# A change to a kernel

A Trainium2 kernel in raw Bass. Each change is traced through the code before it is run; then its result is given, and at the end why.

## The inputs

From the reference program:

~~~python
kernel_name = 'mk_adaln_attn_ffn_d1_seqx_r4_2db937'
~~~

The reference program's inputs, by name, type and shape:

~~~text
x: float32 [32, 64, 1024]
cond_128: float32 [32, 128]
fside_S_0: float32 [64]
L0_cond_W0: float32 [128, 128]
L0_cond_b0: float32 [128]
L0_cond_W1: float32 [128, 128]
L0_cond_b1: float32 [128]
L0_cond_W2: float32 [128, 8]
L0_cond_b2: float32 [8]
L0_cond_weight: float32 [8, 64, 64, 1]
L0_cond_bias_k: float32 [8, 64]
L0_attn_w_attn: float32 [3072, 1024]
L0_attn_w_proj: float32 [1024, 1024]
L0_attn_adapter_wte: float32 [10, 1024]
L0_attn_gating: float32 [1]
L0_cond2_weight: float32 [64, 16, 9]
L0_cond2_c_weight: float32 [64, 128]
L0_ffn_W_base: float32 [1024, 1024]
L0_ffn_b_base: float32 [1024]
L0_ffn_W_router: float32 [8, 1024]
L0_ffn_A: float32 [8, 16, 1024]
L0_ffn_B: float32 [8, 1024, 16]
~~~

## The kernel

This version passes the check below. Parts that the changes do not touch are left out, as marked.

~~~python
from contextlib import ExitStack
import numpy as np
import concourse.bass as bass
from concourse import mybir
F32 = mybir.dt.float32
F32R = mybir.dt.float32r
U32 = mybir.dt.uint32
ALU = mybir.AluOpType
ACT = mybir.ActivationFunctionType
AX = mybir.AxisListType.X
ds = bass.ds
P = 128
NB, NC, L = 32, 64, 1024
TOK = NB * NC
HD = 32
GH = P // HD
NG = L // P
UT = 512
NU = TOK // UT
UB = UT // NC
UP = UB // 2
KC = L // P
NP = NB // 2
NA = 10
NE, RANK = 8, 16
NM = 8
OB = NC * NM // P
TAPS, CG = 9, 16
PH = 8
CONV = NC // CG
NF = L + NE * RANK + NE
SCALE = 1.0 / float(np.sqrt(HD))
ASCALE = 1.0 / float(np.sqrt(L))
LORA_SCALE = 32 / RANK
HALF_SWAP = [(i + HD // 2) % HD for i in range(HD)]
Q_, K_, V_ = 0, 1, 2
MLP_COLS = (NB, P, 1, P, 1, NM, NC)
MIX_COLS = (OB * NC, OB, P // NM)
DMA_RING = 1024
def wait(eng, sem, value):
    if not isinstance(value, int) or value > 0:
        eng.wait_ge(sem, value)
def split_passes(hi_l, lo_l, hi_r, lo_r):
    return ((hi_l, hi_r), (hi_l, lo_r), (lo_l, hi_r))
class Space:
    def __init__(self, nc, prefix, at):
        self.nc, self.prefix, self.at = nc, prefix, at
    def take(self, name, shape, dt=F32):
        t = self.nc.alloc_sbuf_tensor_at(f"{self.prefix}_{name}", shape, dt, offset=self.at)
        self.at += -(-int(np.prod(shape[1:])) * 4 // 32) * 32
        return t
def split_columns(t, widths):
    ends = np.cumsum(widths)
    return [t[:, int(e - w):int(e)] for w, e in zip(widths, ends)]
def mixing(nc, ctx, d, psum, z, z_f, ctx_dram, first_weights, at):
    wst, whi, wlo, whi_f, w_in, w_hi, w_lo = first_weights
    NX = UP
    DC = 3
    bank = [psum[:, 512 * i:512 * (i + 1)] for i in range(8)]
    sb = Space(nc, "m", at).take
    def sem(name):
        return ctx.enter_context(nc.semaphore(name))
# ... lines 63 to 106 left out
    NCONST = 4
    zbank = [bank[6 - 2 * j:8 - 2 * j] for j in range(NX)]
    agg_psum, aggb_psum = bank[2:4], bank[0:2]
    def turns(eng, turn, between=None):
        turn(0)
        if between:
            between()
        for it in range(1, NP // NX):
            turn(it)
# ... lines 116 to 133 left out
    def tensor(pe):
        pe.wait_ge(mlp_in, 16)
        pe.matmul(bank[0][:, 0:NB], w0, condT, start=True, stop=True).then_inc(mlp_mm, 1)
        pe.matmul(bank[1][0:NB, 2 * NB:2 * NB + NC], condT, cwT, start=True, stop=True).then_inc(ctx_mm, 1)
        pe.wait_ge(mlp_act, 1)
        pe.matmul(bank[0][:, 64:64 + NB], w1, h0[:], start=True, stop=True).then_inc(mlp_mm, 1)
        pe.wait_ge(mlp_act, 2)
        pe.wait_ge(consts, 16 * NCONST)
        pe.wait_ge(ones_set, 1)
        pe.matmul(bank[0][0:NB, 128:128 + NM], h1[:], w2, start=True, stop=False)
        pe.matmul(bank[0][0:NB, 128:128 + NM], ones[0:1, 0:NB], b2[:], start=False, stop=True).then_inc(mlp_mm, 1)
        pe.wait_ge(soft, 5)
        pe.matmul(bank[1][:, 0:NB], att_wide[:].rearrange("b o k -> b (o k)"), ident[:], start=True, stop=True
                  ).then_inc(att_turned, 1)
        pe.wait_ge(att_spread, 1)
        for n in range(OB):
# ... lines 150 to 153 left out
            if n % 2:
                mm.then_inc(agg_mm, 1)
        pe.wait_ge(bias_wide, 1)
        for n in range(OB):
            wait(pe, aggb_copied[n % 2], n // 2)
            pe.matmul(aggb_psum[n % 2][:], biask_wide[:, n, :], att_sel[:].rearrange("p b o i -> p (b o i)"),
                      start=True, stop=True).then_inc(aggb_mm, 1)
        pe.wait_ge(agg_copied, 4)
        def turn(it):
            for j in range(NX):
# ... lines 164 to 168 left out
                for c in range(KC):
                    mm = pe.matmul(zbank[j][c // 4][:, (c % 4) * P:(c % 4 + 1) * P],
                                   xbuf[j][:, c * P:(c + 1) * P],
                                   aggT[:, ds(it * NX + j, 1), :, :].rearrange("p a b o -> p (a b o)"),
                                   start=True, stop=True)
                mm.then_inc(z_mm[j], 1)
        turns(pe, turn)
    def z_place(z, it, j, part, c0, c1):
        return z[:, ds(it, 1), part, c0:c1, j * P:(j + 1) * P].rearrange("p a c t -> p (a c) t")
    def agg_copy(copy, q, b):
        return copy(aggT[NC * b:NC * (b + 1), :, b, 32 * q:32 * q + 32].rearrange("p b o -> p o b"),
                    agg_psum[q][NC * b:NC * (b + 1), :].rearrange("p (o b) -> p o b", b=NP))
    def bias_copy(copy, n):
        o = P // NM
        return copy(aggb[:].rearrange("p (i b o) -> p b o i", b=2, o=NC)[:, :, n * o:(n + 1) * o, :],
                    aggb_psum[n % 2][:].rearrange("p (b o i) -> p b o i", b=2, i=NP))
    def scalar(act):
# ... lines 186 to 192 left out
        for b in range(2):
            agg_copy(lambda o, i: act.activation(o, i, ACT.Copy), 0, b).then_inc(agg_copied, 1)
        for n in range(1, OB, 2):
            act.wait_ge(aggb_mm, n + 1)
            bias_copy(lambda o, i: act.activation(o, i, ACT.Copy), n).then_inc(aggb_copied[1], 1)
        def split_weights():
            act.wait_ge(w_in, 16)
            for x in (K_, Q_, V_):
                act.activation(whi[:, :, x, :], wst[:, :, x, :], ACT.Copy).then_inc(w_hi[x], 1)
        def turn(it):
            for j in range(NX):
                act.wait_ge(z_sum[j], it + 1)
                act.activation(z_place(z, it, j, 0, 0, KC), zt[j][:], ACT.Copy).then_inc(z_hi[j], 1)
        turns(act, turn, split_weights)
    def z_lo(eng, it, j, c0, c1):
        return eng.tensor_tensor(z_place(z, it, j, 1, c0, c1), zt[j][:, c0:c1, :], z_place(z_f, it, j, 0, c0, c1),
                                 ALU.subtract)
    def gpsimd(pool):
        pool.memset(aggT[:], 0.0).then_inc(cleared, 1)
        def turn(it):
            for j in range(NX):
                pool.wait_ge(z_hi[j], it + 1)
                z_lo(pool, it, j, DC, KC).then_inc(z_lo_pool[j], 1)
        turns(pool, turn)
    def vector(dve):
# ... lines 218 to 221 left out
        dve.wait_ge(ctx_mm, 1)
        dve.tensor_tensor(ctx_bias[:], bank[1][0:NB, 2 * NB:2 * NB + NC], fside[:], ALU.add).then_inc(ctx_set, 1)
        dve.wait_ge(mlp_mm, 3)
        dve.reduce_max(stat[:, 0:1], bank[0][0:NB, 128:128 + NM], AX).then_inc(soft, 1)
# ... lines 226 to 249 left out
        def split_weights(names):
            for x in names:
                dve.wait_ge(w_hi[x], 1)
                dve.tensor_tensor(wlo[:, :, x, :], wst[:, :, x, :], whi_f[:, :, x, :], ALU.subtract
                                  ).then_inc(w_lo[x], 1)
        def make_lo(it, j):
            dve.wait_ge(z_hi[j], it + 1)
            z_lo(dve, it, j, 0, DC).then_inc(z_lo_dve[j], 1)
# ... lines 258 to 277 left out
def program(nc, d, psum, z, zbase, y_dram, x1_dram, ctx_dram, weights, out):
    wst, whi, wlo, whi_f, w_in, w_hi, w_lo = weights
    bank = [psum[:, 512 * i:512 * (i + 1)] for i in range(8)]
    with ExitStack() as ctx:
        def sem(name):
            return ctx.enter_context(nc.semaphore(name))
        Z = 2 * KC * UT * 4
# ... lines 285 to 306 left out
        both = Space(nc, "", adapters.at)
# ... lines 308 to 325 left out
        vbd = sb("vbd", [P, UP, 2, 2, 2 * HD])
        prob = [sb(f"prob{t}", [P, 8, NC]) for t in range(2)]
        pT = [sb(f"pT{t}", [P, UP, P]) for t in range(2)]
# ... lines 329 to 342 left out
        ysb = sb("ysb", [P, UT])
# ... lines 344 to 363 left out
        NST = 3
        wf_raw = [raw0[:], raw1[:], raw2[:]]
        PL = 5
        WF_DVE = (2, 5, 7)
        bS, bPT, bY, bAD, bQ, bK, bV = bank[0:2], bank[2], bank[3], bank[4], bank[5], bank[6], bank[7]
        AKT, AVS = 2 * P, 3 * P
        AR = GH * NA
        bF, bC, bP, bT = psum[:, 0:3 * 512], psum[:, 3 * 512:5 * 512], psum[:, 5 * 512:7 * 512], psum[:, 7 * 512:8 * 512]
        CW = 388
        cuts = [(512 * i, CW * i, min(CW * (i + 1), NF)) for i in range(3)]
        HID = 512 * 2 + L - 2 * CW
# ... lines 375 to 378 left out
        mm_done = {Q_: sem("a_q_mm"), K_: sem("a_k_mm"), V_: sem("a_v_mm")}
        turned = {Q_: sem("a_q_turned"), K_: sem("a_k_turned")}
        rotated = {Q_: sem("a_q_rotated"), K_: sem("a_k_rotated")}
        rot_step = sem("a_rot_step")
        kbd_set = sem("a_kbd_set")
# ... lines 384 to 401 left out
        ainv = sem("a_ainv")
        agated = sem("a_agated")
        aprobs = sem("a_aprobs")
        a_tr = sem("a_a_tr")
        aT_copied = sem("a_aT_copied")
        akv_mm = sem("a_akv_mm")
        akv_copied = sem("a_akv_copied")
        avs_set = sem("a_avs_set")
        avh_set = sem("a_avh_set")
        aweighted = sem("a_aweighted")
        aprob_hi = sem("a_aprob_hi")
        ak_tr = sem("a_ak_tr")
        akbd_set = sem("a_akbd_set")
        avbd_set = sem("a_avbd_set")
        y_mm = sem("a_y_mm")
        y_copied = sem("a_y_copied")
        y_out = sem("a_y_out")
        NCONST, NCLEAR, NFCONST = 10, 5, 3
        fconsts = sem("f_consts")
        edges = sem("f_edges")
        wp_in = sem("f_wp_in")
        wp_hi = sem("f_wp_hi")
        wp_lo_pool = sem("f_wp_lo_pool")
        wp_lo_dve = sem("f_wp_lo_dve")
        wf_in = [sem(f"f_wf_in{i}") for i in range(NST)]
        wf_hi_set = sem("f_wf_hi")
        wf_lo_pool = sem("f_wf_lo_pool")
        wf_lo_dve = sem("f_wf_lo_dve")
        ctxb_in = sem("f_ctxb_in")
        y_in = sem("f_y_in")
        y_hi = sem("f_y_hi")
# ... lines 433 to 460 left out
            nc, ctx, d, psum, z, z[:, :, :, :, :].bitcast(F32), ctx_dram, weights, adapters_at)
        mix_sync, mix_gpsimd, mix_tensor, mix_scalar, mix_vector = parts
        def wait_z(eng, units):
            eng.wait_ge(z_lo_pool[UP - 1], units)
            eng.wait_ge(z_lo_dve[UP - 1], units)
        block = ctx.enter_context(nc.Block())
        def first(g, u):
            return isinstance(g, int) and g == 0 and u == 0
        def last(g):
            return isinstance(g, int) and g == NG - 1
        def refill(g, u):
            return u == NU - 1 and not last(g)
        def wf_lo_count(i):
            made = [k for k in range(i + 1) if (k in WF_DVE) == (i in WF_DVE)]
            return (wf_lo_dve if i in WF_DVE else wf_lo_pool), len(made)
        @block.sync
        def _(sp):
            mix_sync(sp)
            wait_z(sp, NU)
            for dst, src in ((wte, "wteT"), (cosT, "cos"), (sinT, "sin"), (mask, "mask"), (ident, "ident"),
                             (gate, "gate"), (asel, "asel"), (amask, "amask"), (afold, "afold"), (alow, "alow")):
                sp.dma_start(dst[:], d[src]).then_inc(consts, 16)
            for dst, src in ((iota, "iota"), (loraB, "loraB"), (toep, "toep")):
                sp.dma_start(dst[:], d[src]).then_inc(fconsts, 16)
            def store_y(g, u):
                sp.wait_ge(y_copied, NU * g + u + 1)
                sp.dma_start(y_dram[u * UP:(u + 1) * UP, :, ds(g, 1), :].rearrange("i p a t -> p i (a t)"),
                             ysb[:].rearrange("p (i t) -> p i t", i=UP)).then_inc(y_out, 16)
            def load_wf(i):
                if i >= NST:
                    sp.wait_ge(*wf_lo_count(i - NST))
                sp.dma_start(wf_raw[i % NST], d["wffnT"][i]).then_inc(wf_in[i % NST], 16)
            def load_y(p):
                wait(sp, y_lo, p)
                sp.dma_start(yst[:], y_dram[ds(p, 1)].rearrange("a p k t -> p (a k) t")).then_inc(y_in, 16)
            def load_x(p):
                wait(sp, x1_set, p)
                sp.dma_start(xt[:], d["x"][ds(p * 2, 2)].rearrange("b c l -> (b c) l")).then_inc(x_in, 16)
            def early(u):
                if u == 1:
                    sp.wait_ge(mm_done[V_], NU * (NG - 1) + 1)
                    for c in range(KC):
                        sp.dma_start(wp_raw[:, c, :], d["wprojT"][c]).then_inc(wp_in, 16)
                if u == NU - 1:
                    sp.wait_ge(wp_lo_pool, PL)
                    sp.wait_ge(y_out, 16 * (NU * (NG - 1) + 1))
                    load_y(0)
                    load_x(0)
                    sp.wait_ge(wp_lo_dve, KC - PL)
                    load_wf(0)
            def unit_step(g, u):
                if last(g):
                    early(u)
                if not first(g, u):
                    store_y(*((g, u - 1) if u else (g - 1, NU - 1)))
                if u == 2 and not last(g):
                    for x in (Q_, K_, V_):
                        sp.wait_ge(w_lo[x], g + 1)
                    sp.dma_start(wst[:], d["wqkvT"][ds(g + 1, 1)].rearrange("a p k x c -> p (a k) x c")
                                 ).then_inc(w_in, 16)
            def put_aside(p):
                sp.wait_ge(x1_set, p + 1)
                sp.dma_start(x1_dram[ds(p, 1)].rearrange("a t l -> (a t) l"), x1[:]).then_inc(x1_out, 16)
            def spread(p):
                sp.wait_ge(x1_out, 16 * (p + 1))
                wait(sp, conv_mm, 2 * p)
                for f in range(PH):
                    q, u = (f - TAPS // 2) % PH, int(f < TAPS // 2)
                    sp.dma_start(x8[CG * f:CG * (f + 1), :, u:u + L // PH],
                                 x1_dram[ds(p, 1)].rearrange("a (g c) (q m) -> (a c) g q m", c=CG, q=PH)[:, :, q, :]
                                 ).then_inc(x8_in, 16)
            def store_out(p):
                sp.wait_ge(out_set, p + 1)
                sp.dma_start(out[ds(p * 2, 2)].rearrange("b c l -> (b c) l"), osb[:]).then_inc(stored, 16)
            for n in range(NG * NU):
                unit_step(n // NU, n % NU)
            sp.wait_ge(scores, 2 * NG * NU)
            sp.wait_ge(ascores, NG * NU)
            for i in range(1, NST + 1):
                load_wf(i)
# ... lines 541 to 550 left out
            load_x(1)
            sp.wait_ge(y_out, 16 * NG * NU)
            sp.dma_start(bbase[:], d["bbase"]).then_inc(bbase_in, 16)
            load_y(2)
            put_aside(1)
            spread(1)
            def pair_step(p, ahead):
                if ahead >= 2:
                    load_x(p + 2)
                if ahead >= 3:
                    load_y(p + 3)
                store_out(p)
                if ahead >= 2:
                    put_aside(p + 2)
                    spread(p + 2)
# ... lines 566 to 569 left out
        def _(pool):
            mix_gpsimd(pool)
            wait_z(pool, NU)
            for t in (kbd, vbd, akbd):
                pool.memset(t[:], 0.0).then_inc(cleared, 1)
            for t in (wte2, aprob):
                pool.memset(t[:].bitcast(F32), 0.0).then_inc(cleared, 1)
            pool.wait_ge(mm_done[V_], NU * NG - 1)
            for c in range(PL):
                pool.wait_ge(wp_hi, c + 1)
                pool.tensor_tensor(wplo[:, c, :], wp_raw[:, c, :], wphi[:, c, :].bitcast(F32), ALU.subtract
                                   ).then_inc(wp_lo_pool, 1)
            for i in range(KC):
                if i not in WF_DVE:
                    pool.wait_ge(wf_hi_set, i + 1)
                    pool.tensor_tensor(wflo[:, i, :], wf_raw[i % NST], wfhi[:, i, :].bitcast(F32), ALU.subtract
                                       ).then_inc(wf_lo_pool, 1)
            pool.wait_ge(fconsts, 16 * NFCONST)
            def add_bias(p):
                pool.wait_ge(x1_set, p + 1)
                wait(pool, out_set, p)
                pool.tensor_tensor(x1b[:].rearrange("p (m q) -> p q m", q=PH), x1[:].rearrange("p (q m) -> p q m", q=PH),
                                   bbase[:].rearrange("p (m q) -> p q m", q=PH), ALU.add).then_inc(x1b_set, 1)
            def pair_step(p, ahead):
                if ahead >= 1:
                    add_bias(p + 1)
            pool.wait_ge(wf_lo_pool, KC - len(WF_DVE))
            pool.wait_ge(bbase_in, 16)
            add_bias(0)
            for p in range(NP):
                pair_step(p, min(3, NP - 1 - p))
        @block.tensor
        def _(pe):
            mix_tensor(pe)
            def attend_scores(m, groups):
                pe.wait_ge(rotated[Q_], m + 1)
                pe.wait_ge(kbd_set, m + 1)
                wait(pe, aT_copied, m)
                wait(pe, pT_copied, 2 * m)
                wait(pe, ashifted, m)
                pe.wait_ge(akbd_set, groups)
                pe.wait_ge(avs_set, groups)
                for i in range(UP):
                    for b in range(2):
                        mm = pe.matmul(bAD[NC * b:NC * (b + 1), i * GH * NA:(i + 1) * GH * NA],
                                       qr[:, (2 * i + b) * NC:(2 * i + b + 1) * NC],
                                       akbd[:].rearrange("p h a -> p (h a)"), start=True, stop=True)
                mm.then_inc(ascores, 1)
                for s in range(UP):
                    for b in range(2):
                        for t in range(2):
                            heads = slice(2 * HD * t, 2 * HD * (t + 1))
                            mm = pe.matmul(bS[t][NC * b:NC * b + NC, s * 2 * NC:(s + 1) * 2 * NC],
                                           qr[heads, (2 * s + b) * NC:(2 * s + b + 1) * NC],
                                           kbd[heads, 2 * s + b, :, :].rearrange("p h k -> p (h k)"),
                                           start=True, stop=True)
                            if s == UP - 1 and b == 1:
                                mm.then_inc(scores, 1)
            def attend_transposes(m):
                pe.wait_ge(aprobs, m + 1)
                for i in range(UP):
                    tr = pe.transpose(bS[0][:, i * P:(i + 1) * P], aprob[:, i, :].bitcast(F32),
                                      ident[:])
                tr.then_inc(a_tr, 1)
                wait(pe, pT_copied, 2 * m)
                for t, dst in ((0, bPT), (1, bS[1])):
                    pe.wait_ge(probs, 2 * m + t + 1)
                    for j in range(4):
                        tr = pe.transpose(dst[:, j * P:(j + 1) * P],
                                          prob[t][:, 2 * j:2 * j + 2, :].rearrange("p h k -> p (h k)"), ident[:])
                    tr.then_inc(p_tr, 1)
            def attend_values(m, groups):
                pe.wait_ge(aT_copied, m + 1)
                pe.wait_ge(avbd_set, groups)
                wait(pe, y_copied, m)
                pe.matmul(bY[:], avbd[:], aT[:], start=True, stop=True)
                pe.wait_ge(vbd_set, m + 1)
                pe.wait_ge(pT_copied, 2 * m + 2)
                for s in range(UP):
                    for b in range(2):
                        for hp in range(2):
                            mm = pe.matmul(bY[2 * HD * hp:2 * HD * (hp + 1), (2 * s + b) * NC:(2 * s + b + 1) * NC],
                                           vbd[:, s, b, hp, :], pT[hp][:, s, NC * b:NC * b + NC],
                                           start=False, stop=True, skip_group_check=True)
                mm.then_inc(y_mm, 1)
            def turn_adapter(g):
                pe.wait_ge(akv_copied, g + 1)
                pe.matmul(bAD[:, AVS:AVS + P], asel[:], akv[:, P:2 * P], start=True, stop=True)
                pe.matmul(bAD[:, AKT:AKT + NA], akv[:, 0:P], afold[:], start=True, stop=True).then_inc(ak_tr, 1)
            def project_qkv(x, dst, g, u):
                pe.wait_ge(w_lo[x], g + 1)
                for c in range(KC):
                    if x == V_ and u == 0 and c == KC // 2:
                        turn_adapter(g)
                    for i, (w, zs) in enumerate(split_passes(whi, wlo, z[:, u, 0, c, :], z[:, u, 1, c, :])):
                        mm = pe.matmul(dst, w[:, c, x, :], zs,
                                       start=(c == 0 and i == 0), stop=(c == KC - 1 and i == 2))
                mm.then_inc(mm_done[x], 1)
            def turn_values(m):
                pe.wait_ge(vT_copied, m + 1)
                for i in range(UP):
                    tr = pe.transpose(bV[:, i * P:(i + 1) * P], vT[:, i * P:(i + 1) * P], ident[:])
                tr.then_inc(v_tr, 1)
            def project_adapter(g, n):
                pe.wait_ge(wte_lo, 1)
                pe.wait_ge(w_lo[V_], g + 1)
                wait(pe, ashifted, n)
                for c in range(KC):
                    for i, w in enumerate((whi, wlo)):
                        mm = pe.matmul(bAD[:, 0:2 * P], wte2[:, c * 2 * NA:c * 2 * NA + P],
                                       w[:, c, K_:V_ + 1, :].rearrange("p x c -> p (x c)"),
                                       start=(c == 0 and i == 0), stop=(c == KC - 1 and i == 1))
                mm.then_inc(akv_mm, 1)
            def unit_step(g, u):
                n = NU * g + u
                groups = g + 1 if u else g
                att = not first(g, u)
                if isinstance(g, int) and g == 0:
                    wait_z(pe, u + 1 if u == 0 else NU)
                if not att:
                    for j in range(2):
                        pe.wait_ge(z_sum[j], NP // UP)
                if att:
                    attend_scores(n - 1, groups)
                    turn_values(n - 1)
                wait(pe, turned[K_], n)
                project_qkv(K_, bK, g, u)
                wait(pe, turned[Q_], n)
                project_qkv(Q_, bQ, g, u)
                if u == 0:
                    project_adapter(g, n)
                if att:
                    attend_transposes(n - 1)
                wait(pe, vbd_set, n)
                project_qkv(V_, bV, g, u)
                if att:
                    attend_values(n - 1, groups)
            def project_out(p, c0, c1):
                if c0 == 0:
                    pe.wait_ge(y_lo, p + 1)
                    wait(pe, x1_set, p)
                for c in range(c0, c1):
                    for i, (y, w) in enumerate(split_passes(yhi, ylo, wphi, wplo)):
                        for n in range(2):
                            mm = pe.matmul(bP[:, n * 512:(n + 1) * 512], y[:, c, :], w[:, c, n * 512:(n + 1) * 512],
                                           start=(c == 0 and i == 0), stop=(c == KC - 1 and i == 2))
                if c1 == KC:
                    mm.then_inc(proj_mm, 1)
            def convolve(p):
                pe.wait_ge(x8_in, 16 * PH * (p + 1))
                wait(pe, conv_set, 2 * p)
                for b in range(2):
                    for g in range(CONV):
                        for j in range(2):
                            o = 512 * b + P * g
                            mm = pe.matmul(bC[:, o:o + P], x8[:, CONV * b + g, j:j + P], toep[:, g, j, :],
                                           start=(j == 0), stop=(j == 1))
                    mm.then_inc(conv_mm, 1)
            def last_layer(p, columns, c):
                if isinstance(p, int) and p == 0:
                    pe.wait_ge(*wf_lo_count(c))
                if c == 0:
                    pe.wait_ge(c_lo, 2 * (p + 1))
                for i, (a, w) in enumerate(split_passes(chi, clo, wfhi, wflo)):
                    for k in columns:
                        if c == 0 and i == 0:
                            wait(pe, bank_free[k], p)
                        at, n0, n1 = cuts[k]
                        mm = pe.matmul(bF[:, at:at + n1 - n0], a[:, c, :], w[:, c, n0:n1],
                                       start=(c == 0 and i == 0), stop=(c == KC - 1 and i == 2))
                        if c == KC - 1 and i == 2 and k == 2:
                            mm.then_inc(hidden_mm, 1)
                        if c == KC - 1 and i == 2 and k == 1:
                            mm.then_inc(ffn_mm, 1)
            def turn_hidden(p):
                pe.wait_ge(hw_set, p + 1)
                wait(pe, hwT_set, p)
                pe.transpose(bT[:, 0:P], hw[:], ident[:]).then_inc(hw_tr, 1)
            def low_rank(p):
                if isinstance(p, int) and p == 0:
                    pe.wait_ge(lora_lo, 1)
                pe.wait_ge(hwT_set, p + 1)
                for k in (2, 0, 1):
                    at, n0, n1 = cuts[k]
                    n1 = min(n1, L)
                    for h, w in split_passes(hwThi, hwTlo, loraBhi, loraBlo):
                        mm = pe.matmul(bF[:, at:at + n1 - n0], h[:], w[:, n0:n1],
                                       start=False, stop=True, skip_group_check=True)
                    if k != 0:
                        mm.then_inc(lora_mm, 1)
            for n in range(NG * NU):
                unit_step(n // NU, n % NU)
            m = NG * NU - 1
            attend_scores(m, NG)
            turn_values(m)
            pe.wait_ge(turned[Q_], NG * NU)
            pe.wait_ge(turned[K_], NG * NU)
            pe.wait_ge(wp_lo_pool, PL)
            pe.wait_ge(wp_lo_dve, KC - PL)
            project_out(0, 0, KC)
            attend_transposes(m)
            attend_values(m, NG)
            project_out(1, 0, 6)
            pe.wait_ge(fconsts, 16 * NFCONST)
            pe.wait_ge(y_copied, NG * NU)
            pe.wait_ge(ashifted, NG * NU)
            pe.wait_ge(edges, 2)
            convolve(0)
            project_out(1, 6, KC)
            def pair_step(p, ahead):
                if ahead >= 2:
                    for c in range(KC):
                        last_layer(p, (2, 0, 1), c)
# ... lines 783 to 787 left out
                    project_out(p + 2, 5, KC)
                    return
                for k in (2, 0, 1):
                    if k == 1:
# ... lines 792 to 800 left out
        def _(act):
            mix_scalar(act)
            act.wait_ge(consts, 16 * NCONST)
            act.wait_ge(cleared, NCLEAR)
            act.activation(wte2_parts[:, :, 0, :], wte[:], ACT.Copy).then_inc(wte_hi, 1)
            def split_hi(x, g, n):
                act.wait_ge(w_in, 16 * g + 16)
                wait(act, mm_done[x], n)
                if x != Q_:
                    wait(act, akv_mm, g)
                act.activation(whi[:, :, x, :], wst[:, :, x, :], ACT.Copy).then_inc(w_hi[x], 1)
            def attend_exp(m):
                for t in range(2):
                    act.wait_ge(shifted, 2 * m + t + 1)
                    act.activation(prob[t][:], prob[t][:], ACT.Exp, scale=SCALE).then_inc(exped, 1)
                act.wait_ge(ashifted, m + 1)
                act.activation(atmp[:], atmp[:], ACT.Exp, scale=ASCALE).then_inc(aexped, 1)
            def attend_copies(m):
                act.wait_ge(a_tr, m + 1)
                wait(act, y_mm, m)
                act.activation(aT[:], bS[0][:], ACT.Copy).then_inc(aT_copied, 1)
                for t, src in ((0, bPT), (1, bS[1])):
                    act.wait_ge(p_tr, 2 * m + t + 1)
                    act.activation(pT[t][:].rearrange("p s q -> p (s q)"), src[:], ACT.Copy).then_inc(pT_copied, 1)
            def y_copy(m):
                act.wait_ge(y_mm, m + 1)
                wait(act, y_out, 16 * m)
                act.activation(ysb[:], bY[:], ACT.Copy).then_inc(y_copied, 1)
            def wproj_hi(c0, c1):
                for c in range(c0, c1):
                    act.wait_ge(mm_done[V_], NU * (NG - 1) + 2)
                    act.wait_ge(wp_in, 16 * KC)
                    act.activation(wphi[:, c, :], wp_raw[:, c, :], ACT.Copy).then_inc(wp_hi, 1)
            def wffn_hi(i0, i1):
                for i in range(i0, i1):
                    act.wait_ge(mm_done[V_], NU * NG)
                    act.wait_ge(wf_in[i % NST], 16 * (i // NST + 1))
                    act.activation(wfhi[:, i, :], wf_raw[i % NST], ACT.Copy).then_inc(wf_hi_set, 1)
            def split_y(p):
                act.wait_ge(y_in, 16 * (p + 1))
                wait(act, proj_mm, p)
                act.activation(yhi[:], yst[:], ACT.Copy).then_inc(y_hi, 1)
            def split_conv(p):
                wait(act, ffn_mm, p)
                for b in range(2):
                    act.wait_ge(conv_set, 2 * p + b + 1)
                    act.activation(chi[:, :, NC * b:NC * (b + 1)], ct[:, :, NC * b:NC * (b + 1)], ACT.Copy
                                   ).then_inc(c_hi, 1)
            def route_and_copy(p):
                act.wait_ge(route, ROUTE_EXP + ROUTE_ALL * p)
                act.activation(rs[:, 1:2], rs[:, 0:1], ACT.Exp).then_inc(route_exp, 1)
                act.wait_ge(hw_tr, p + 1)
                wait(act, lora_mm, 2 * p)
                act.activation(hwThi[:], bT[:, 0:P], ACT.Copy).then_inc(hwT_hi, 1)
            def unit_step(g, u):
                n = NU * g + u
                att = not first(g, u)
                if att:
                    attend_exp(n - 1)
                act.wait_ge(rotated[K_], n + 1)
                wait(act, scores, 2 * n)
                for h in range(GH):
                    cp = act.activation(kbd[HD * h:HD * (h + 1), :, h % 2, :],
                                        kr[HD * h:HD * (h + 1), :].rearrange("p (b k) -> p b k", k=NC), ACT.Copy)
                cp.then_inc(kbd_set, 1)
                if refill(g, u):
                    split_hi(K_, g + 1, n + 1)
                if u == 0:
                    act.wait_ge(akv_mm, g + 1)
                    wait(act, ak_tr, g)
                    act.activation(akv[:], bAD[0:2 * NA, 0:2 * P], ACT.Copy).then_inc(akv_copied, 1)
                if att:
                    attend_copies(n - 1)
                if last(g) and u == 2:
                    wproj_hi(0, 4)
                if last(g) and u == NU - 1:
                    split_y(0)
                if refill(g, u):
                    split_hi(Q_, g + 1, n + 1)
                if u == 0:
                    act.wait_ge(ak_tr, g + 1)
                    wait(act, ascores, n)
                    for h in range(GH):
                        cp = act.activation(akbd[HD * h:HD * (h + 1), h, :], bAD[HD * h:HD * (h + 1), AKT:AKT + NA],
                                            ACT.Copy)
                    cp.then_inc(akbd_set, 1)
                act.wait_ge(mm_done[V_], n + 1)
                wait(act, v_tr, n)
                act.activation(vT[:], bV[:], ACT.Copy).then_inc(vT_copied, 1)
                if refill(g, u):
                    split_hi(V_, g + 1, n + 1)
                if att:
                    y_copy(n - 1)
                act.wait_ge(v_tr, n + 1)
                wait(act, y_mm, n)
                for b in range(2):
                    for h in range(2):
                        cp = act.activation(
                            vbd[NC * h:NC * (h + 1), :, b, :, HD * h:HD * (h + 1)],
                            bV[NC * b:NC * (b + 1), :].rearrange("p (s a h e) -> p s a h e", s=UP, a=2, h=2)[:, :, :, h, :],
                            ACT.Copy)
                cp.then_inc(vbd_set, 1)
                if last(g) and u == 2:
                    wproj_hi(4, KC)
            for n in range(NG * NU):
                unit_step(n // NU, n % NU)
            wffn_hi(0, 1)
            m = NG * NU - 1
            attend_exp(m)
            wffn_hi(1, 4)
# ... lines 911 to 913 left out
            wffn_hi(4, KC - 1)
            act.wait_ge(y_out, 16 * NG * NU)
            act.wait_ge(fconsts, 16 * NFCONST)
            act.activation(loraBhi[:], loraB[:], ACT.Copy).then_inc(lora_hi, 1)
            wffn_hi(KC - 1, KC)
            split_conv(0)
            def pair_step(p, ahead):
                if ahead >= 2:
                    split_y(p + 2)
                route_and_copy(p)
                if ahead >= 1:
                    split_conv(p + 1)
# ... lines 926 to 928 left out
        def _(dve):
# ... lines 930 to 936 left out
            def split_lo(x, g, n):
                dve.wait_ge(w_hi[x], g + 1)
                wait(dve, mm_done[x], n)
                if x != Q_:
                    wait(dve, akv_mm, g)
                dve.tensor_tensor(wlo[:, :, x, :], wst[:, :, x, :], whi_f[:, :, x, :], ALU.subtract
                                  ).then_inc(w_lo[x], 1)
            def rotate(x, src, dst, n, used, count):
                tab = [t[:].rearrange("p (a k) -> p a k", a=1).broadcast_to([P, UB, NC]) for t in (cosT, sinT)]
                i = 0 if x == K_ else 2
                dve.wait_ge(mm_done[x], n + 1)
                wait(dve, rotated[Q_ if x == K_ else K_], n if x == K_ else n + 1)
                for s, c in used:
                    wait(dve, s, c)
                dve.tensor_tensor(dst[:].rearrange("p (b k) -> p b k", k=NC),
                                  src[:].rearrange("p (b k) -> p b k", k=NC), tab[0], ALU.mult).then_inc(rot_step, 1)
                dve.stream_shuffle(rot[:], src[:], HALF_SWAP).then_inc(turned[x], 1)
                dve.wait_ge(turned[x], n + 1)
                r = rot[:].rearrange("p (b k) -> p b k", k=NC)
                dve.tensor_tensor(r, r, tab[1], ALU.mult).then_inc(rot_step, 1)
                dve.wait_ge(rot_step, 4 * n + i + 2)
                dve.tensor_tensor(dst[:], dst[:], rot[:], ALU.add).then_inc(rotated[x], 1)
            def attend_softmax(m):
                maskb = mask[:].rearrange("p (a k) -> p a k", a=1).broadcast_to([P, 8, NC])
                def spread(t, k):
                    return stat[:, t, k, :].rearrange("p (a b) -> p a b", b=1).broadcast_to([P, 8, NC])
                def aspread(k):
                    return astat[:, k, :].rearrange("p (a b) -> p a b", b=1).broadcast_to([P, UP * GH, NA])
                for t in range(2):
                    dve.wait_ge(scores, 2 * m + t + 1)
                    wait(dve, p_tr, 2 * m)
                    dve.tensor_tensor(prob[t][:], bS[t][:].rearrange("p (a k) -> p a k", k=NC), maskb, ALU.add
                                      ).then_inc(masked, 1)
                    dve.wait_ge(masked, 2 * m + t + 1)
                    dve.tensor_reduce(stat[:, t, 0, :], prob[t][:], AX, ALU.max).then_inc(row_max, 1)
                    dve.wait_ge(row_max, 2 * m + t + 1)
                    dve.tensor_tensor(prob[t][:], prob[t][:], spread(t, 0), ALU.subtract).then_inc(shifted, 1)
                dve.wait_ge(ascores, m + 1)
                asrc = bAD[:, 0:UP * GH * NA].rearrange("p (a k) -> p a k", k=NA)
                dve.tensor_reduce(astat[:, 0, :], asrc, AX, ALU.max).then_inc(amax, 1)
                dve.wait_ge(amax, m + 1)
                wait(dve, aprobs, m)
                dve.tensor_tensor(atmp[:], asrc, aspread(0), ALU.subtract).then_inc(ashifted, 1)
                for t in range(2):
                    dve.wait_ge(exped, 2 * m + t + 1)
                    dve.tensor_reduce(stat[:, t, 1, :], prob[t][:], AX, ALU.add).then_inc(row_sum, 1)
                    dve.wait_ge(row_sum, 2 * m + t + 1)
                    dve.reciprocal(stat[:, t, 2, :], stat[:, t, 1, :]).then_inc(inverted, 1)
                    dve.wait_ge(inverted, 2 * m + t + 1)
                    dve.tensor_tensor(prob[t][:], prob[t][:], spread(t, 2), ALU.mult).then_inc(probs, 1)
                dve.wait_ge(aexped, m + 1)
                dve.tensor_reduce(astat[:, 1, :], atmp[:], AX, ALU.add).then_inc(asum, 1)
                dve.wait_ge(asum, m + 1)
                dve.reciprocal(astat[:, 2, :], astat[:, 1, :]).then_inc(ainv, 1)
                dve.wait_ge(ainv, m + 1)
                dve.tensor_scalar(astat[:, 2, :], astat[:, 2, :], gate[:, 0:1], None, ALU.mult).then_inc(agated, 1)
                dve.wait_ge(agated, m + 1)
                wait(dve, a_tr, m)
                dve.tensor_tensor(atmp[:], atmp[:], aspread(2), ALU.mult).then_inc(aweighted, 1)
                dve.wait_ge(aweighted, m + 1)
                parts = aprob[:, :, 0:3 * AR].rearrange("p i (c k) -> p i c k", c=3)
                flat = atmp[:].rearrange("p (i h) a -> p i (h a)", i=UP)
                dve.tensor_copy(parts[:, :, 0:3:2, :],
                                flat.rearrange("p i (c k) -> p i c k", c=1).broadcast_to([P, UP, 2, AR])
                                ).then_inc(aprob_hi, 1)
                dve.wait_ge(aprob_hi, m + 1)
                dve.tensor_tensor(aprob[:, :, AR:2 * AR], flat, aprob[:, :, 0:AR].bitcast(F32), ALU.subtract
                                  ).then_inc(aprobs, 1)
            def wproj_lo(c0, c1):
                for c in range(c0, c1):
                    dve.wait_ge(mm_done[V_], NU * NG - 1)
                    dve.wait_ge(wp_hi, c + 1)
                    dve.tensor_tensor(wplo[:, c, :], wp_raw[:, c, :], wphi[:, c, :].bitcast(F32), ALU.subtract
                                      ).then_inc(wp_lo_dve, 1)
            def wffn_lo(i):
                dve.wait_ge(wf_hi_set, i + 1)
                dve.tensor_tensor(wflo[:, i, :], wf_raw[i % NST], wfhi[:, i, :].bitcast(F32), ALU.subtract
                                  ).then_inc(wf_lo_dve, 1)
            def split_y(p):
                dve.wait_ge(y_hi, p + 1)
                wait(dve, proj_mm, p)
                dve.tensor_tensor(ylo[:], yst[:], yhi[:].bitcast(F32), ALU.subtract).then_inc(y_lo, 1)
            def residual(p):
                dve.wait_ge(proj_mm, p + 1)
                dve.wait_ge(x_in, 16 * (p + 1))
                wait(dve, x1b_set, p)
                wait(dve, x1_out, 16 * p)
                dve.tensor_tensor(x1[:].rearrange("p (q m) -> p m q", q=PH), bP.rearrange("p (m q) -> p m q", q=PH),
                                  xt[:].rearrange("p (m q) -> p m q", q=PH), ALU.add).then_inc(x1_set, 1)
            def convolved(p):
                wait(dve, c_lo, 2 * p)
                wait(dve, ffn_mm, p)
                for b in range(2):
                    tokens = slice(NC * b, NC * (b + 1))
                    dve.wait_ge(conv_mm, 2 * p + b + 1)
                    dve.tensor_tensor(
                        ct[:, :, tokens].rearrange("p q (g o) -> p g q o", g=CONV),
                        bC[:, 512 * b:512 * (b + 1)].rearrange("p (g q o) -> p g q o", g=CONV, q=PH),
                        ctxb[:, ds(p * P + b * NC, NC)].rearrange("p (g a o) -> p g a o", g=CONV, a=1)
                        .broadcast_to([P, CONV, PH, CG]), ALU.add).then_inc(conv_set, 1)
                    dve.wait_ge(c_hi, 2 * p + b + 1)
                    dve.tensor_tensor(clo[:, :, tokens], ct[:, :, tokens], chi[:, :, tokens].bitcast(F32), ALU.subtract
                                      ).then_inc(c_lo, 1)
            def router(p):
                base = ROUTE_ALL * p
                count = [0]
                def then(ins):
                    ins.then_inc(route, 1)
                    count[0] += 1
                    dve.wait_ge(route, base + count[0])
# ... lines 1047 to 1055 left out
                dve.wait_ge(route_exp, p + 1)
                then(dve.tensor_scalar(rs[:, 2:3], rs[:, 1:2], 1.0, None, ALU.add))
                then(dve.reciprocal(rs[:, 3:4], rs[:, 2:3]))
                then(dve.tensor_scalar(rs[:, 6:7], rs[:, 3:4], LORA_SCALE, None, ALU.mult))
                then(dve.tensor_tensor(rs[:, 7:8], rs[:, 1:2], rs[:, 6:7], ALU.mult))
                for k in range(2):
                    then(dve.tensor_scalar(we[:, k, :], iota[:], rs[:, 4 + k:5 + k], rs[:, 6 + k:7 + k],
                                           ALU.is_equal, ALU.mult))
                then(dve.tensor_tensor(we[:, 2, :], we[:, 0, :], we[:, 1, :], ALU.add))
                assert count[0] == ROUTE_ALL
                wait(dve, hw_tr, p)
# ... lines 1067 to 1069 left out
                                  ALU.mult).then_inc(hw_set, 1)
                dve.wait_ge(hwT_hi, p + 1)
                wait(dve, lora_mm, 2 * p)
                dve.tensor_tensor(hwTlo[:], bT[:, 0:P], hwThi[:].bitcast(F32), ALU.subtract).then_inc(hwT_set, 1)
            def finish(p):
                dve.wait_ge(lora_mm, 2 * p + 1)
                dve.wait_ge(x1b_set, p + 1)
                wait(dve, stored, 16 * p)
                dve.tensor_tensor(osb[:, 2 * CW:L], bF[:, 1024:HID], x1b[:, 2 * CW:L], ALU.add).then_inc(hidden_free, 1)
                dve.wait_ge(lora_mm, 2 * p + 2)
                dve.tensor_tensor(osb[:, 0:2 * CW].rearrange("p (a c) -> p a c", a=2),
                                  bF[:, 0:1024].rearrange("p (a c) -> p a c", a=2)[:, :, 0:CW],
                                  x1b[:, 0:2 * CW].rearrange("p (a c) -> p a c", a=2), ALU.add).then_inc(out_set, 1)
            def unit_step(g, u):
                n = NU * g + u
                if not first(g, u):
                    attend_softmax(n - 1)
                rotate(K_, bK, kr, n, ((kbd_set, n),), n)
                if last(g) and u == NU - 1:
                    wproj_lo(PL, KC - 1)
                rotate(Q_, bQ, qr, n, ((scores, 2 * n), (ascores, n)), n)
                if refill(g, u):
                    split_lo(K_, g + 1, n + 1)
                    split_lo(Q_, g + 1, n + 1)
                    split_lo(V_, g + 1, n + 1)
                if u == 0:
                    dve.wait_ge(akbd_set, g + 1)
                    wait(dve, avbd_set, g)
                    dve.tensor_tensor(avs[:], bAD[:, AVS:AVS + P], amask[:], ALU.mult).then_inc(avs_set, 1)
                    dve.wait_ge(avs_set, g + 1)
                    dve.tensor_scalar(avh[:], avs[:], alow[:, 0:1], None, ALU.mult).then_inc(avh_set, 1)
                    dve.wait_ge(avh_set, g + 1)
                    wait(dve, y_mm, n)
                    dve.tensor_tensor(avbd[:], avs[:], avh[:].bitcast(F32), ALU.subtract).then_inc(avbd_set, 1)
                if last(g) and u == NU - 1:
                    wproj_lo(KC - 1, KC)
                    split_y(0)
            for n in range(NG * NU):
                unit_step(n // NU, n % NU)
            attend_softmax(NG * NU - 1)
            wffn_lo(WF_DVE[0])
            residual(0)
            split_y(1)
            wffn_lo(WF_DVE[1])
            dve.wait_ge(fconsts, 16 * NFCONST)
            dve.wait_ge(ctxb_in, 16)
            dve.wait_ge(wp_lo_dve, KC - PL)
            convolved(0)
            wffn_lo(WF_DVE[2])
            residual(1)
            dve.wait_ge(y_out, 16 * NG * NU)
            dve.wait_ge(lora_hi, 1)
            dve.tensor_tensor(loraBlo[:], loraB[:], loraBhi[:].bitcast(F32), ALU.subtract).then_inc(lora_lo, 1)
            def pair_step(p, ahead):
                if ahead >= 2:
                    split_y(p + 2)
                router(p)
                if ahead >= 2:
                    finish(p)
                if ahead >= 1:
                    convolved(p + 1)
                if ahead < 2:
                    finish(p)
                if ahead >= 2:
                    residual(p + 2)
            for p in range(NP):
                pair_step(p, min(3, NP - 1 - p))
ROUTE_EXP, ROUTE_ALL = 3, 12
def build(nc, d, out):
    y_dram = nc.dram_tensor("y_scratch", (NP, P, NG, P), F32).ap()
    ctx_dram = nc.dram_tensor("ctx_scratch", (1, TOK), F32).ap()
    x1_dram = nc.dram_tensor("x1_scratch", (NP, P, L), F32).ap()
    with ExitStack() as ctx:
        psum = ctx.enter_context(nc.psum_tensor("psum", [P, 8 * 512], F32))
        zbase = -(-nc.sbuf_base // 32) * 32
        z = ctx.enter_context(nc.sbuf_tensor("z", [P, NU, 2, KC, UT], F32R))
        wst = ctx.enter_context(nc.sbuf_tensor("w_st", [P, KC, 3, P], F32))
        whi = ctx.enter_context(nc.sbuf_tensor("w_hi", [P, KC, 3, P], F32R))
        wlo = ctx.enter_context(nc.sbuf_tensor("w_lo", [P, KC, 3, P], F32R))
        w_in = ctx.enter_context(nc.semaphore("w_in"))
        w_his = {x: ctx.enter_context(nc.semaphore(f"w_hi_set{x}")) for x in (Q_, K_, V_)}
        w_los = {x: ctx.enter_context(nc.semaphore(f"w_lo_set{x}")) for x in (Q_, K_, V_)}
        weights = (wst, whi, wlo, whi[:, :, :, :].bitcast(F32), w_in, w_his, w_los)
        program(nc, d, psum, z, zbase, y_dram, x1_dram, ctx_dram, weights, out)
def constants():
# ... lines 1155 to 1160 left out
    return {
        "asel": ((row[None, :] % NA == np.arange(2 * NA)[:, None] % NA) & (part < 3)[None, :]).astype(np.float32),
        "afold": np.tile(np.eye(NA, dtype=np.float32), (2, 1)),
        "alow": (part == 2)[:, None].astype(np.float32),
        "amask": ((row[:, None] // NA == np.arange(P)[None, :] // HD) & (part < 3)[:, None]).astype(np.float32),
        "cos": np.tile(np.concatenate([cos, cos], 0), (GH, 1)),
        "sin": np.tile(np.concatenate([-sin, sin], 0), (GH, 1)),
        "mask": np.where(k <= q, 0.0, -1e30).astype(np.float32),
        "ident": np.eye(P, dtype=np.float32),
        "iota": np.tile(np.arange(NE, dtype=np.float32), (P, 1)),
# ... lines 1171 to 1201 left out
def kernel(**inputs):
# ... lines 1203 to 1206 left out
    for name, a in {**layouts({k: np.asarray(a) for k, a in inputs.items()}), **constants()}.items():
        a = np.ascontiguousarray(a)
        arrays[f"in_{name}"] = a
        d[name] = nc.dram_tensor(f"in_{name}", a.shape, mybir.dt.from_np(a.dtype), kind="ExternalInput").ap()
    out = nc.dram_tensor("out_0", (NB, NC, L), F32, kind="ExternalOutput").ap()
# ... lines 1212 to 1215 left out
~~~

## The check

Each version is built for the chip and then run in the instruction-level simulator with its race detector on. The run must end, and the outputs must be finite and agree with the reference within bounds. A version can fail by a data race, a semaphore race, a deadlock, NaN or inf, wrong values, a read of memory that it has not written, or a refusal by the build. The simulator fills memory that was never written with NaN and refuses most reads of bytes that still belong to an earlier tile. The race detector takes semaphore waits and drains, with what follows from them, as order. Queue order serves between TensorE's matmuls and transposes, except in the row-tile case below; on another engine it does not order a compute instruction's write after an earlier compute instruction's read, whatever the distance. It also counts as data races, when nothing orders them, two engines on one PSUM bank and 32-partition quadrant, reads included; two matmuls from different row tiles of one tiling mode into one bank and quadrant; and two Pool instructions in which different Q7 cores both read or both write the same 16 partitions, the cores being counted from each operand's start partition. A wait on an engine's compute instruction covers its earlier compute instructions. Most reads of SBUF or PSUM bytes last written under another tensor's name are refused, padding included.

## Change 1, to the kernel above

~~~diff
--- before.py
+++ after.py
@@ -414,6 +414,7 @@
         akbd_set = sem("a_akbd_set")
         avbd_set = sem("a_avbd_set")
         y_mm = sem("a_y_mm")
+        y_even = sem("a_y_even")
         y_copied = sem("a_y_copied")
         y_out = sem("a_y_out")
         NCONST, NCLEAR, NFCONST = 10, 5, 3
@@ -473,6 +474,8 @@
         def wf_lo_count(i):
             made = [k for k in range(i + 1) if (k in WF_DVE) == (i in WF_DVE)]
             return (wf_lo_dve if i in WF_DVE else wf_lo_pool), len(made)
+        def odd_heads(m):
+            return bK if m < NG * NU - 1 else bV
         @block.sync
         def _(sp):
             mix_sync(sp)
@@ -645,13 +648,18 @@
                 pe.matmul(bY[:], avbd[:], aT[:], start=True, stop=True)
                 pe.wait_ge(vbd_set, m + 1)
                 pe.wait_ge(pT_copied, 2 * m + 2)
+                if m < NG * NU - 1:
+                    pe.wait_ge(turned[K_], m + 2)
                 for s in range(UP):
                     for b in range(2):
                         for hp in range(2):
-                            mm = pe.matmul(bY[2 * HD * hp:2 * HD * (hp + 1), (2 * s + b) * NC:(2 * s + b + 1) * NC],
-                                           vbd[:, s, b, hp, :], pT[hp][:, s, NC * b:NC * b + NC],
-                                           start=False, stop=True, skip_group_check=True)
-                mm.then_inc(y_mm, 1)
+                            for h, dst in enumerate((bY, odd_heads(m))):
+                                rows = slice(NC * h, NC * (h + 1))
+                                mm = pe.matmul(dst[2 * HD * hp:2 * HD * (hp + 1), (2 * s + b) * NC:(2 * s + b + 1) * NC],
+                                               vbd[rows, s, b, hp, :], pT[hp][rows, s, NC * b:NC * b + NC],
+                                               start=(h == 1), stop=True, skip_group_check=True)
+                                if s == UP - 1 and b == 1 and hp == 1:
+                                    mm.then_inc(y_mm, 1)
             def turn_adapter(g):
                 pe.wait_ge(akv_copied, g + 1)
                 pe.matmul(bAD[:, AVS:AVS + P], asel[:], akv[:, P:2 * P], start=True, stop=True)
@@ -693,6 +701,7 @@
                     attend_scores(n - 1, groups)
                     turn_values(n - 1)
                 wait(pe, turned[K_], n)
+                wait(pe, y_copied, n - 1)
                 project_qkv(K_, bK, g, u)
                 wait(pe, turned[Q_], n)
                 project_qkv(Q_, bQ, g, u)
@@ -817,15 +826,15 @@
                 act.activation(atmp[:], atmp[:], ACT.Exp, scale=ASCALE).then_inc(aexped, 1)
             def attend_copies(m):
                 act.wait_ge(a_tr, m + 1)
-                wait(act, y_mm, m)
+                wait(act, y_mm, 2 * m)
                 act.activation(aT[:], bS[0][:], ACT.Copy).then_inc(aT_copied, 1)
                 for t, src in ((0, bPT), (1, bS[1])):
                     act.wait_ge(p_tr, 2 * m + t + 1)
                     act.activation(pT[t][:].rearrange("p s q -> p (s q)"), src[:], ACT.Copy).then_inc(pT_copied, 1)
             def y_copy(m):
-                act.wait_ge(y_mm, m + 1)
+                act.wait_ge(y_mm, 2 * m + 2)
                 wait(act, y_out, 16 * m)
-                act.activation(ysb[:], bY[:], ACT.Copy).then_inc(y_copied, 1)
+                act.activation(ysb[:], bY[:], ACT.Copy).then_inc(y_even, 1)
             def wproj_hi(c0, c1):
                 for c in range(c0, c1):
                     act.wait_ge(mm_done[V_], NU * (NG - 1) + 2)
@@ -892,7 +901,7 @@
                 if att:
                     y_copy(n - 1)
                 act.wait_ge(v_tr, n + 1)
-                wait(act, y_mm, n)
+                wait(act, y_mm, 2 * n)
                 for b in range(2):
                     for h in range(2):
                         cp = act.activation(
@@ -1002,6 +1011,9 @@
                 dve.wait_ge(aprob_hi, m + 1)
                 dve.tensor_tensor(aprob[:, :, AR:2 * AR], flat, aprob[:, :, 0:AR].bitcast(F32), ALU.subtract
                                   ).then_inc(aprobs, 1)
+            def add_odd_heads(m):
+                dve.wait_ge(y_even, m + 1)
+                dve.tensor_tensor(ysb[:], odd_heads(m)[:], ysb[:], ALU.add).then_inc(y_copied, 1)
             def wproj_lo(c0, c1):
                 for c in range(c0, c1):
                     dve.wait_ge(mm_done[V_], NU * NG - 1)
@@ -1082,6 +1094,8 @@
                                   x1b[:, 0:2 * CW].rearrange("p (a c) -> p a c", a=2), ALU.add).then_inc(out_set, 1)
             def unit_step(g, u):
                 n = NU * g + u
+                if n >= 2:
+                    add_odd_heads(n - 2)
                 if not first(g, u):
                     attend_softmax(n - 1)
                 rotate(K_, bK, kr, n, ((kbd_set, n),), n)
@@ -1099,16 +1113,18 @@
                     dve.wait_ge(avs_set, g + 1)
                     dve.tensor_scalar(avh[:], avs[:], alow[:, 0:1], None, ALU.mult).then_inc(avh_set, 1)
                     dve.wait_ge(avh_set, g + 1)
-                    wait(dve, y_mm, n)
+                    wait(dve, y_mm, 2 * n)
                     dve.tensor_tensor(avbd[:], avs[:], avh[:].bitcast(F32), ALU.subtract).then_inc(avbd_set, 1)
                 if last(g) and u == NU - 1:
                     wproj_lo(KC - 1, KC)
                     split_y(0)
             for n in range(NG * NU):
                 unit_step(n // NU, n % NU)
+            add_odd_heads(NG * NU - 2)
             attend_softmax(NG * NU - 1)
             wffn_lo(WF_DVE[0])
             residual(0)
+            add_odd_heads(NG * NU - 1)
             split_y(1)
             wffn_lo(WF_DVE[1])
             dve.wait_ge(fconsts, 16 * NFCONST)
~~~

### Trace

1. The diff, hunk by hunk.
- A new semaphore `y_even` is added.
- `odd_heads(m)` gives `bK` (bank 6) for m < 31 and `bV` (bank 7) for m = 31, since NG = 8 and NU = 4.
- `attend_values` gains a wait on `turned[K_]` of m + 2. Each K=128 matmul becomes two of 64 rows: h = 0 into `bY` (bank 3) with start False, and h = 1 into the odd bank with start True. `y_mm` now rises twice per m.
- PE `unit_step` gains `wait(pe, y_copied, n - 1)` before `project_qkv(K_, ...)`.
- The ACT waits on `y_mm` double, and `y_copy` now increments `y_even`.
- The new DVE `add_odd_heads(m)` adds the odd bank into `ysb` and increments `y_copied`.
- DVE `unit_step` n calls `add_odd_heads(n - 2)`. The avbd wait doubles. Calls for m = 30 and m = 31 stand after the loop.

2. Arithmetic of the split. The `vbd` copy writes rows `NC * h:NC * (h + 1)` only at columns `HD * h:HD * (h + 1)`, and the rest is the memset zero. Rows 0-63 and rows 64-127 therefore give the two partial sums of the same 64x64 output, and adding the banks restores the old value. `pT[hp][rows, ...]` and `vbd[rows, ...]` start on the same partition, 0 or 64, so the operands match.

3. Do the flags lose data? In bank 3, `avbd` has start True and covers all 128 partitions and 512 columns, and the h = 0 matmuls then add. In bank 6 every h = 1 matmul has start True. The Trainium skill's PSUM page says this clears the bits of the whole bank in the quadrants written, but not the data. Each 64-column block is written once and never accumulated, so clearing neighbours' bits is harmless.

4. Row tiles. h = 0 occupies rows 0-63 and writes bank 3; h = 1 occupies rows 64-127 and writes bank 6 or 7. The two row tiles never share a bank here. The `avbd` matmul and `project_qkv` use all 128 rows, which is another mode. In `attend_scores`, `bS[t]` keeps each 64-row tile in its own bank.

5. `y_mm` counts. For m = 0 the values after it are 1 and 2; for m = 31 they are 63 and 64. `y_copy(0)` waits for 2 and `y_copy(30)` for 62, totals that require both final matmuls. `attend_copies(m)` waits for 2m, vbd and avbd for 2n. All mean "everything through the preceding m".

6. Bank 6 in the steady loop. At step n = 1, `attend_values(0)` waits for `turned[K_]` of 2, which DVE's shuffle of step 1 gives after its first multiply, so both reads of K are over. At n = 2, `project_qkv(K_, ...)` waits for `y_copied` of 1, from `add_odd_heads(0)` at the head of DVE step 2. At n = 31 it waits for 30, which covers m = 29. The K projection and the odd sums thus alternate in order inside the loop.

7. `ysb`. ACT `y_copy(m)` waits for `y_out` of 16m, so the store of m - 1 has landed; that store waited for `y_copied` of m, behind the DVE add. DVE waits for `y_even` of m + 1, and the store of m waits for `y_copied` of m + 1. Reader and writer are ordered both ways. The add has one PSUM input and one SBUF input, legal on DVE.

8. Could the later `y_copied` hang the loop? At n = 2, DVE's first act needs `y_even` of 1, from ACT step 1, which needs `y_mm` of 2 from the end of PE step 1; that needs only DVE's `rotate(K_)` of step 1. PE step 2 needs DVE's head of step 2. SP's load of `wst` at u = 2 of group 0 follows `store_y(0, 1)`, needing `y_copied` of 2 from DVE's head of step 3. ACT's `y_copy(1)` in step 2 does not need that load. No cycle appears. Near the end, SP step 31 waits for `wp_lo_dve` of 3 before `store_y(7, 2)`, and `y_copy(30)` waits for `y_out` of 480, the store of m = 29, issued a step earlier.

9. The tail for bank 6. PE step 31 ends with `attend_values(30)`, whose odd sums go to `bK`, bank 6. What holds bank 6 until DVE has read it? Step 6's guard, `wait(pe, y_copied, n - 1)`, exists only in `unit_step`, and there is no step 32. After the loop PE runs `attend_scores(31)`, `turn_values(31)`, waits for `turned[Q_]` and `turned[K_]` of 32, `wp_lo_pool`, `wp_lo_dve`, and then `project_out(0, 0, KC)`. That writes `bP`, which is `psum[:, 5*512:7*512]`: banks 5 and 6. Its n = 1 half is exactly `bK`.

10. Does some wait in that chain cover the read by `add_odd_heads(30)`? On DVE the order is step 31, ending in `wproj_lo(KC - 1, KC)` and `split_y(0)`, then `add_odd_heads(NG * NU - 2)`, then `attend_softmax(31)`. `project_out(0, ...)` waits for `pe.wait_ge(y_lo, 1)`, raised by `split_y(0)`, which comes before the add. `wait(pe, x1_set, 0)` is empty. `turned` of 32 and `wp_lo_dve` of 3 are also earlier DVE instructions. In `attend_scores(31)` the waits `rotated[Q_]` 32 and `ashifted` 31 are earlier on DVE; `kbd_set` 32, `aT_copied` 31 and `pT_copied` 62 are ACT's and come before `y_copy(30)`. `vT_copied` of 32 also precedes `y_copy(30)`. None follows the add.

11. The first PE wait that does follow it is `wait(pe, y_copied, m)` of 31 in `attend_values(31)`, after `project_out(0, ...)` has already written bank 6. The DVE read and the PE write of the same bytes, and of one bank and quadrant, therefore have no order. If PE comes first, the odd sums of m = 30 are overwritten as well.

12. Remaining places. For m = 31 bank 7 is free: `vbd_set` of 32 follows ACT's last reads of `bV`, and PE waits for `y_copied` of 32 before `convolve(0)`. The scalar lines holding the last `y_copy` are left out, but the finding does not rest on them.

13. Weighing. The loop is guarded, the arithmetic holds and no hang was found. The unordered pair in the tail, `add_odd_heads(30)` against `project_out(0, ...)` in bank 6, is present on every schedule because no wait separates them. Wrong values in y would be a possible consequence, but the race is met first. The forecast is a failure by data race.

Verdict before the run: it fails with a data race (chance of passing: 4 in 100).

### Result

The version failed with a data race.

~~~text
PsumBankConflict: PSUM bank conflict (core 0): PE WRITE(psum) and the earlier DVE READ(psum) both use PSUM bank 6, partitions 0-31, and nothing orders them: the earlier instruction is DVE instruction #1023 and engine PE is only synchronized with DVE instructions through #1022.
Prior Instruction I-12817 : DVE TensorTensor wait:S[a_y_even]>=31 out=[dt.float32@a_ysb_99_set:[[512, 128], [1, 512]]] in=[dt.float32@psum_set+3072:[[4096, 128], [1, 512]], dt.float32@a_ysb_99_set:[[512, 128], [1, 512]]] op=AluOpType.add  update:S[a_y_copied]++1
Current Instruction I-6477 :  PE Matmult out=[dt.float32@psum_set+3072:[[4096, 128], [1, 512]]] in=[dt.float32r@f_wphi_50_set+512:[[8192, 128], [1, 512]], dt.float32r@f_yhi_55_set:[[1024, 128], [1, 128]]] start_tensor_calc=True stop_tensor_calc=False tile_size=(128, 128) tile_position=(0, 0) 
~~~

## Trying a fix

Steps 9 to 11 found it: I-12817 is `add_odd_heads(30)` (it waits `a_y_even` >= 31), I-6477 the n = 1 half of `project_out(0, 0, KC)` in bank 6. PE's waits reach DVE #1022, one short of #1023. That project needs `y_copied` of 31 before it.

~~~diff
--- before.py
+++ after.py
@@ -776,4 +776,5 @@
             pe.wait_ge(wp_lo_pool, PL)
             pe.wait_ge(wp_lo_dve, KC - PL)
+            pe.wait_ge(y_copied, NG * NU - 1)
             project_out(0, 0, KC)
             attend_transposes(m)
~~~

`y_copied` of 31 is raised by `add_odd_heads(30)` itself, so the bank 6 read ends before PE writes. The add needs `y_even` of 31 from ACT step 31, which rests on V and odd-head matmuls PE has already issued and on the store of m = 29, so no cycle appears. For m = 31, `odd_heads` is bank 7, and `y_copied` of 32 comes before `convolve(0)`. The left-out ACT and SP tail lines remain the main risk. Chance of passing: 88 in 100.

The patched version passed the check.

The run confirms that the added wait orders the bank 6 read before `project_out(0, 0, KC)` and that no further fault or hang shows, left-out tail lines included; the patched version was not run on a chip. It cures the fault. It gives up the overlap of the first projection with `add_odd_heads(30)`, also for the half in bank 5.

## Why change 1 failed

The deciding rule, from the check and the PSUM page of the Trainium skill, is that PE and DVE may not touch one bank and 32-partition quadrant unordered. In the kernel before the change the last DVE readers of bank 6 ahead of `project_out(0, 0, KC)` were in `rotate(K_)`, covered by `turned[K_]` of 32.

A chip is at risk too: an overlap raises `PSUM_COLLISION` with wrong reads, and an early PE write destroys the sums. How often the timing meets there is not run.

The trace in hindsight. The forecast was right, and by the real cause: steps 9 and 10 decided it, and they hold.

Step 11 is false where it says "The first PE wait that does follow it is `wait(pe, y_copied, m)` of 31". `attend_transposes(31)` comes earlier and waits for `aprobs` of 32, raised in `attend_softmax(31)` after the add on DVE. That wait also follows `project_out(0, ...)`, so the finding stands.

Step 8 is false where it says that the end of PE step 1 "needs only DVE's `rotate(K_)` of step 1": `attend_transposes(0)` also waits for `aprobs` of 1 and `probs` of 2, from DVE's `attend_softmax(0)`. These stand before `rotate(K_)` in DVE step 1, so no cycle follows.

The patched version settles step 8's doubt about a hang, and steps 4 and 12 on row tiles and bank 7, as far as the check goes. Step 12 set aside the left-out scalar lines with the last `y_copy`; nothing decisive rested on them.

To carry over. When a loop's result is newly parked in a PSUM bank and read one or more steps later, check the code after the loop: every later writer on another engine of that bank and 32-partition quadrant, under any view such as `bP`, must be ordered after the last delayed read, by a wait of its own or by order that it already has, such as an earlier wait on its engine, since a guard inside the loop body ends with the loop.
